# A change to a kernel

A Trainium2 kernel in Tile for eight cores. Each change is traced through the code before it is run; then its result is given, and at the end why.

## The reference

~~~python
import numpy as np
import jax
import jax.numpy as jnp
def _softmax(x, axis=-1):
    return jax.nn.softmax(x, axis=axis)
def _gelu(x):
    return jax.nn.gelu(x, approximate=True)
def _silu(x):
    return jax.nn.silu(x)
def _sigmoid(x):
    return jax.nn.sigmoid(x)
def _layernorm(x, axis=-1, eps=1e-5):
    m = jnp.mean(x, axis=axis, keepdims=True)
    v = jnp.var(x, axis=axis, keepdims=True)
    return (x - m) / jnp.sqrt(v + eps)
def _scatter_add(tgt, idx, src, axis=0):
    return tgt.at[idx].add(src)
def _segment_sum(src, seg, n):
    return jax.ops.segment_sum(src, seg, n)
kernel_name = 'mk_adj_preln_d2_adj_512_1dd73d'
def setup_float32(seed: int = 0):
    np.random.seed(seed)
    _w = jnp.asarray
    def _rec_inputs():
        import jax
        import jax.numpy as jnp
        _gk = jax.random.key(0)
        x = -0.0005207 + 1.001 * jax.random.normal(jax.random.fold_in(_gk, 1), (128, 128, 512), jnp.float32)
        _a = jax.random.bernoulli(jax.random.fold_in(_gk, 2), 0.0625, (128, 128, 128))
        _a = jnp.logical_or(_a, jnp.eye(128, dtype=bool))
        _af = _a.astype(jnp.float32)
        adj = _af
        return x, adj
    x, adj = _rec_inputs()
    def _L0_gnn_setup():
        import jax, jax.numpy as jnp
        import numpy as np
        N = 4096
        F_IN = 512
        UNITS = 64
        HEADS = 8
        NEG_BIG = -10000000000.0
        key = jax.random.key(0)
        ks = jax.random.split(key, 7)
        X = jax.random.normal(ks[0], (1, N, F_IN), dtype=jnp.float32)
        A = (jax.random.uniform(ks[1], (1, N, N)) < 0.008).astype(jnp.float32)
        A = jnp.maximum(A, jnp.eye(N, dtype=jnp.float32)[None])
        glorot = lambda k, shp: jax.random.uniform(k, shp, jnp.float32, -1.0, 1.0) * jnp.sqrt(6.0 / (shp[-2] + shp[-1]))
        W = glorot(ks[2], (HEADS, F_IN, UNITS))
        b = jnp.zeros((HEADS, UNITS), dtype=jnp.float32)
        a_self = glorot(ks[3], (HEADS, UNITS, 1))[..., 0]
        a_neigh = glorot(ks[4], (HEADS, UNITS, 1))[..., 0]
        return {'X': X, 'A': A, 'W': W, 'b': b, 'a_self': a_self, 'a_neigh': a_neigh}
    _L0_gnn_all = _L0_gnn_setup()
    _L0_gnn_in = {k: v for k, v in _L0_gnn_all.items() if k in ('W', 'b', 'a_self', 'a_neigh', )}
    del _L0_gnn_all
    def _L1_gnn_setup():
        import jax, jax.numpy as jnp
        import numpy as np
        EPS_LN = 1e-05
        def hypergraph_conv(x, adj, W, b):
            N, C, _ = adj.shape
            H = (adj != 0).astype(x.dtype)
            w = adj.reshape(N, -1)[:, :C]
            xw = jnp.einsum('ncd,hd->nch', x, W)
            Dn = jnp.einsum('nce,ne->nc', H, w)
            Dn = jnp.where(Dn > 0, 1.0 / Dn, 0.0)
            Be = H.sum(axis=1)
            Be = jnp.where(Be > 0, 1.0 / Be, 0.0)
            m = Be[:, :, None] * jnp.einsum('nce,nch->neh', H, xw)
            out = Dn[:, :, None] * jnp.einsum('nce,neh->nch', H, m)
            return out + b
        def layer_norm(x, g, b):
            mu = jnp.mean(x, axis=-1, keepdims=True)
            var = jnp.var(x, axis=-1, keepdims=True)
            return (x - mu) * jax.lax.rsqrt(var + EPS_LN) * g + b
        key = jax.random.key(0)
        ks = jax.random.split(key, 4)
        N, C, Din, Dh, Dout = (16, 1024, 512, 1024, 512)
        x = jax.random.normal(ks[0], (N, C, Din), dtype=jnp.float32)
        adj = jax.random.uniform(ks[1], (N, C, C), dtype=jnp.float32, minval=0.1, maxval=1.0)
        W1 = jax.random.normal(ks[2], (Dh, Din), dtype=jnp.float32) * (1.0 / np.sqrt(Din))
        b1 = jnp.zeros((Dh,), dtype=jnp.float32)
        gamma = jnp.ones((Dh,), dtype=jnp.float32)
        beta = jnp.zeros((Dh,), dtype=jnp.float32)
        W2 = jax.random.normal(ks[3], (Dout, Dh), dtype=jnp.float32) * (1.0 / np.sqrt(Dh))
        b2 = jnp.zeros((Dout,), dtype=jnp.float32)
        return {'x': x, 'adj': adj, 'W1': W1, 'b1': b1, 'gamma': gamma, 'beta': beta, 'W2': W2, 'b2': b2}
    _L1_gnn_all = _L1_gnn_setup()
    _L1_gnn_in = {k: v for k, v in _L1_gnn_all.items() if k in ('W1', 'b1', 'gamma', 'beta', 'W2', 'b2', )}
    del _L1_gnn_all
    return {
        "x": x,
        "adj": adj,
        "L0_gnn_W": _L0_gnn_in["W"],
        "L0_gnn_b": _L0_gnn_in["b"],
        "L0_gnn_a_self": _L0_gnn_in["a_self"],
        "L0_gnn_a_neigh": _L0_gnn_in["a_neigh"],
        "L1_gnn_W1": _L1_gnn_in["W1"],
        "L1_gnn_b1": _L1_gnn_in["b1"],
        "L1_gnn_gamma": _L1_gnn_in["gamma"],
        "L1_gnn_beta": _L1_gnn_in["beta"],
        "L1_gnn_W2": _L1_gnn_in["W2"],
        "L1_gnn_b2": _L1_gnn_in["b2"],
    }
def reference_float32(x, adj, L0_gnn_W, L0_gnn_b, L0_gnn_a_self, L0_gnn_a_neigh, L1_gnn_W1, L1_gnn_b1, L1_gnn_gamma, L1_gnn_beta, L1_gnn_W2, L1_gnn_b2):
    import jax
    import jax.numpy as jnp
    def _L0_gnn_ref(X, A, W, b, a_self, a_neigh):
        import jax, jax.numpy as jnp
        import numpy as np
        N = 4096
        F_IN = 512
        UNITS = 64
        HEADS = 8
        NEG_BIG = -10000000000.0
        feats = jnp.einsum('bnf,hfu->bhnu', X, W)
        e_self = jnp.einsum('bhnu,hu->bhn', feats, a_self)
        e_neigh = jnp.einsum('bhnu,hu->bhn', feats, a_neigh)
        dense = e_self[..., :, None] + e_neigh[..., None, :]
        dense = jax.nn.leaky_relu(dense, negative_slope=0.2)
        dense = dense + NEG_BIG * (1.0 - A[:, None, :, :])
        att = jax.nn.softmax(dense, axis=-1)
        out = jnp.einsum('bhij,bhju->bhiu', att, feats) + b[None, :, None, :]
        out = out.transpose(0, 2, 1, 3).reshape(X.shape[0], X.shape[1], HEADS * UNITS)
        return jax.nn.relu(out)
    def _L1_gnn_ref(x, adj, W1, b1, gamma, beta, W2, b2):
        import jax, jax.numpy as jnp
        import numpy as np
        EPS_LN = 1e-05
        def hypergraph_conv(x, adj, W, b):
            N, C, _ = adj.shape
            H = (adj != 0).astype(x.dtype)
            w = adj.reshape(N, -1)[:, :C]
            xw = jnp.einsum('ncd,hd->nch', x, W)
            Dn = jnp.einsum('nce,ne->nc', H, w)
            Dn = jnp.where(Dn > 0, 1.0 / Dn, 0.0)
            Be = H.sum(axis=1)
            Be = jnp.where(Be > 0, 1.0 / Be, 0.0)
            m = Be[:, :, None] * jnp.einsum('nce,nch->neh', H, xw)
            out = Dn[:, :, None] * jnp.einsum('nce,neh->nch', H, m)
            return out + b
        def layer_norm(x, g, b):
            mu = jnp.mean(x, axis=-1, keepdims=True)
            var = jnp.var(x, axis=-1, keepdims=True)
            return (x - mu) * jax.lax.rsqrt(var + EPS_LN) * g + b
        h = jax.nn.relu(hypergraph_conv(x, adj, W1, b1))
        h = layer_norm(h, gamma, beta)
        y = hypergraph_conv(h, adj, W2, b2)
        return y + x
    h = jnp.maximum(_layernorm(x, axis=-1), 0.0)
    x = x + _L0_gnn_ref(h, adj, L0_gnn_W, L0_gnn_b, L0_gnn_a_self, L0_gnn_a_neigh)
    h = jnp.maximum(_layernorm(x, axis=-1), 0.0)
    x = x + _L1_gnn_ref(h, adj, L1_gnn_W1, L1_gnn_b1, L1_gnn_gamma, L1_gnn_beta, L1_gnn_W2, L1_gnn_b2)
    return x
_drawn_inputs = setup_float32
def setup_float32(seed=0):
    import zlib
    import numpy as np
    out = dict(_drawn_inputs(seed))
    spreads = {'L0_gnn_b': (0.0, 0.1),
     'L1_gnn_b1': (0.0, 0.1),
     'L1_gnn_gamma': (1.0, 0.2),
     'L1_gnn_beta': (0.0, 0.1),
     'L1_gnn_b2': (0.0, 0.359)}
    factors = {'L0_gnn_a_self': 3.605}
    for name, (base, spread) in spreads.items():
        noise = np.random.default_rng([zlib.crc32(name.encode()), seed]).standard_normal(out[name].shape)
        drawn = base * np.exp(spread * noise) if base else spread * noise
        out[name] = jnp.asarray(drawn.astype(out[name].dtype))
    for name, factor in factors.items():
        out[name] = (out[name] * factor).astype(out[name].dtype)
    return out
def setup_inputs():
    return {k: jnp.asarray(v).astype(jnp.bfloat16) for k, v in setup_float32(0).items()}
def reference(**inputs):
    out = reference_float32(**{k: v.astype(jnp.float32) for k, v in inputs.items()})
    return jax.tree.map(lambda v: v.astype(jnp.bfloat16), out)
~~~

## The kernel

This version passes the check below. Parts that the changes do not touch are left out, as marked.

~~~python
import random
import concourse.bass as bass
from concourse import mybir
from concourse.libnrt import PhysicalAddress
from concourse.kernels.custom_comms.operand import get_peer_info
F32 = mybir.dt.float32
BF = mybir.dt.bfloat16
ALU = mybir.AluOpType
AF = mybir.ActivationFunctionType
ENG = mybir.EngineType
PSUM = bass.MemoryType.PSUM
DRAM = bass.MemoryType.DRAM
G = 2
NB = 8
NG = 16
NH = 8
U = 64
HB = 22.8
def input_shard_spec():
    sh = ("core_a", "core_b", "hbm")
    return {"x": (sh, None, None), "adj": (sh, None, None), "L1_gnn_W1": (sh, None), "L1_gnn_W2": (sh, None)}
def _chip_core(arm, rank):
    base = arm.logical - arm.logical % 8
    chip = arm.pa.phys - arm.pa.phys % 8
    for q in range(8):
        pa = PhysicalAddress.from_phys(chip + q)
        if pa.to_logical() == base + rank:
            return pa
    raise AssertionError("no such rank")
class Buf:
    def __init__(self, cls):
        self.cls, self.t, self.writers, self.readers, self.left = cls, None, [], [], 0
class Op:
    def __init__(self, i, eng, dur, fn, due, dma, after, alt):
        self.i, self.eng, self.dur, self.fn, self.due, self.dma, self.after = i, eng, dur, fn, due, dma, after
        self.alts = [(eng, dur, fn), *alt]
        self.deps, self.users, self.bufs, self.start, self.end = set(), [], [], None, None
        self.also, self.behind, self.rank = (), (), None
class Plan:
    LAT = 170
    COLD = 62
    def __init__(self, horizon, penalty, seed, spread):
        self.rng, self.spread = random.Random(seed), spread
        self.ops, self.slots, self.due, self.horizon, self.penalty = [], {}, 0, horizon, penalty
    def cls(self, name, tiles):
        self.slots[name] = [(0, t) for t in tiles]
    def buf(self, cls=None, t=None):
        b = Buf(cls)
        b.t = t
        return b
    def op(self, eng, dur, fn, r=(), w=(), dma=0, after=0, alt=()):
        o = Op(len(self.ops), eng, dur, fn, self.due, dma, after, alt)
        for b in r:
            o.deps.update(b.writers)
        for b in w:
            o.deps.update(b.readers)
        for b in r:
            b.readers.append(o)
        for b in w:
            b.writers.append(o)
        o.bufs = list({id(b): b for b in (*r, *w)}.values())
        for b in o.bufs:
            b.left += 1
        o.deps.discard(o)
        self.ops.append(o)
        return o
    def run(self):
# ... lines 68 to 75 left out
        for o in ops:
            o.lst += self.rng.randint(0, self.spread)
            if o.rank is not None:
                o.lst = o.rank
        free, dma_free, dma_ends, order = {}, 0, [], []
        pending = sorted(ops, key=lambda o: (o.lst, o.i))
        while pending:
            best = None
            for o in pending:
                if best is not None and o.lst - self.horizon > best[0][0]:
                    break
                if any(d.end is None for d in o.deps) or any(d.start is None for d in o.behind):
                    continue
                need = {}
                for b in o.bufs:
                    if b.cls and b.t is None:
                        need[b.cls] = need.get(b.cls, 0) + 1
                if any(len(self.slots[c]) < k for c, k in need.items()):
                    continue
                base = max(0, o.lst - self.horizon, *[free.get(e, 0) for e in o.also], *[d.start + d.dur for d in o.behind])
                if o.dma and len(dma_ends) >= 8 and o.eng == "SP":
                    base = max(base, dma_ends[-8])
                for c, k in need.items():
                    base = max(base, sorted(x[0] for x in self.slots[c])[k - 1])
                pick = None
                for eng, dur, fn in o.alts:
                    t = max(base, free.get(eng, 0))
                    cold = self.COLD * dur // 100 if eng == "PE" and t < 15000 else 0
                    for d in o.deps:
                        t = max(t, d.end + (130 if d.eng == eng and not d.dma else self.LAT))
                    if pick is None or t + dur + self.penalty < pick[0] + pick[1]:
                        pick = (t, dur + cold, eng, fn)
                key = (pick[0], o.lst, o.i)
                if best is None or key < best[0]:
                    best = (key, pick, o)
            assert best is not None, "plan is stuck"
            o = best[2]
            t, o.dur, o.eng, o.fn = best[1]
            for b in o.bufs:
                if b.cls and b.t is None:
                    q = self.slots[b.cls]
                    q.sort(key=lambda x: x[0])
                    b.t = q.pop(0)[1]
            o.start = t
            for e in (o.eng, *o.also):
                free[e] = t + o.dur
            if o.dma:
                dma_free = max(t + o.dur + 1400, dma_free) + o.dma
                o.end = dma_free + 500 + o.after
                if o.eng == "SP":
                    dma_ends.append(o.end)
            else:
                o.end = t + o.dur + o.after
            pending.remove(o)
            for b in o.bufs:
                b.left -= 1
                if b.left == 0 and b.cls:
                    end = max(x.end for x in (*b.readers, *b.writers))
                    self.slots[b.cls].append((end + self.LAT, b.t))
            order.append(o)
        order.sort(key=lambda o: (o.start, o.i))
        return order
def kernel(tc, ins, outs):
    nc = tc.nc
    out = outs[0]
    te, ve, se, po, sy = nc.tensor, nc.vector, nc.scalar, nc.gpsimd, nc.sync
    x, adj = ins["x"], ins["adj"]
    W, b0 = ins["L0_gnn_W"], ins["L0_gnn_b"]
    a_s, a_n = ins["L0_gnn_a_self"], ins["L0_gnn_a_neigh"]
    W1, b1 = ins["L1_gnn_W1"], ins["L1_gnn_b1"]
    gam, bet = ins["L1_gnn_gamma"], ins["L1_gnn_beta"]
    W2, b2 = ins["L1_gnn_W2"], ins["L1_gnn_b2"]
    recv = [nc.dram_tensor(f"recv_buf{b}", [8, G if b < NB - 1 else 1, 128, 512], BF, kind="Internal") for b in range(NB + 1)]
    from contextlib import ExitStack
    with ExitStack() as es:
        cp = es.enter_context(tc.tile_pool(name="const", bufs=1))
        dp = es.enter_context(tc.tile_pool(name="dram", bufs=1, space=DRAM))
        pp = es.enter_context(tc.tile_pool(name="psum", bufs=1, space=PSUM))
        START = 10000
        PER = 13000
        HZ = 60000
        PEN = 700
        SEED = 0
        BOOST = 0
        SPREAD = 0
        SEND = 6000
        SPREAD2 = 75.0 ** 2 / 2
        p = Plan(HZ, PEN, SEED, SPREAD)
        op = p.op
        def ring(name, shape, dt, n):
            p.cls(name, [cp.tile(shape, dt, name=f"{name}{i}") for i in range(n)])
        pts = [pp.tile([128, 1024], BF, name=f"pt{i}") for i in range(2)]
        pss = [pp.tile([128, 512], F32, name=f"ps{i}") for i in range(6)]
        p.cls("pt", pts)
        p.cls("ps", pss)
        p.cls("td", [dp.tile([16, 128], BF, name=f"td{i}") for i in range(3)])
        ring("st", [128, 6], F32, 4)
        ring("mv", [128, G, 2], F32, 8)
        ring("ve", [128, G], F32, 8)
        ring("rs", [128, G], F32, 8)
        ring("nm", [128, G], F32, 8)
        ring("hn", [128, 512], BF, 4)
        ring("hT", [128, 4, 128], BF, 8)
        ring("sz", [128, G, NH], F32, 3)
        ring("sd", [128, G, NH], F32, 3)
        ring("sq", [128, G, NH], BF, 8)
        ring("tt", [128, G, NH], BF, 4)
        ring("tT", [16, 128], BF, 3)
        ring("T", [128, G, NH, 128], BF, 5)
        ring("V2", [128, G, NH, U + 1], BF, 8)
        ring("P", [128, NH, 128], BF, 5)
        ring("ri", [128, 4], F32, 4)
        ring("t", [128, 2, 4, 64], BF, 3)
        ring("x1", [128, 512], BF, 10)
        ring("h2", [128, 512], BF, 6)
        ring("mht", [128, 4, G, 128], BF, 3)
        ring("ss", [128, 4, G], F32, 3)
        ring("a2", [128, G, NH], F32, 8)
        ring("sm", [128, G], F32, 3)
        ring("s2", [128, G], F32, 3)
        ring("xw", [128, 512], BF, 4)
        ring("y", [128, G, 512], BF, 4)
        ring("ci", [128, 2, 2, G], F32, 3)
        ring("cz", [128, 2, G], F32, 3)
        ring("HD", [128, G, 128], BF, 2)
        ring("HDT", [128, G, 128], BF, 2)
        junk = cp.tile([128, 128], BF, name="junk")
        ajunk = cp.tile([128, 512], BF, name="ajunk")
        rts = [cp.tile([128, 8, G, 130], BF, name=f"r{i}") for i in range(3)]
        p.cls("r", rts)
        def const(name, shape, dt=BF):
            return p.buf(t=cp.tile(shape, dt, name=name))
        ident, ones, mean1 = const("ident", [128, 128]), const("ones", [128, 128]), const("mean1", [128, 128])
        half, mhalf = const("half", [128, 16], F32), const("mhalf", [128, 4], F32)
        ablk = const("ablk", [128, 4, 16])
        xt = [cp.tile([128, n, 512], BF, name=f"xt{i}") for i, n in enumerate((2, 2, 4, 4, 4))]
        xb = [p.buf(t=xt[0]), p.buf(t=xt[1])] + [p.buf(t=xt[2 + i // 2][:, 2 * (i % 2):2 * (i % 2) + 2, :]) for i in range(6)]
        ht = [cp.tile([128, n, 128], BF, name=f"ht{i}") for i, n in enumerate((2, 14))]
        H = [p.buf(t=ht[0])] + [p.buf(t=ht[1][:, 2 * i:2 * i + 2, :]) for i in range(7)]
        HT = [const(f"HT{b}", [128, G, 128]) for b in range(NB)]
        MT = [const(f"MT{b}", [128, G, 128]) for b in range(NB)]
        rows = const("rows", [32, 128])
        Wsb = const("Wsb", [128, 4, 512])
        WT = [const(f"WT{t}", [128, 512]) for t in range(4)]
        W1l, W2l = const("W1l", [128, 512]), const("W2l", [64, 1024])
        gmr, btr = const("gmr", [64, 1024]), const("btr", [64, 1024])
        w2f, w2g, w2b = const("w2f", [64, 1024], F32), const("w2g", [64, 1024]), const("w2b", [64, 1024])
        msum, bsum = const("msum", [64, 1], F32), const("bsum", [64, 1], F32)
        bcol = const("bcol", [64, 128])
        wmine = const("wmine", [128, 1088])
        wall = const("wall", [128, 8, 1088])
        B0, B2 = const("B0", [128, 512]), const("B2", [128, 512])
        Va, Gb = const("Va", [128, 4, 16]), const("Gb", [128, 16], F32)
        cols = const("cols", [128, 24])
        vpn, vsq, g2 = const("vpn", [128, 4, 16], F32), const("vsq", [128, 4, 16]), const("g2", [128, 16], F32)
        rinit = p.buf()
        p.due = 10 ** 6
        op("POOL", 60, lambda: po.memset(ident.t[:], 0.0), w=[ident])
        op("POOL", 240, lambda: po.affine_select(out=ident.t[:], in_=ident.t[:], compare_op=ALU.not_equal, fill=1.0, base=0,
                                                 pattern=[[-1, 128]], channel_multiplier=1), r=[ident], w=[ident])
        op("DVE", 60, lambda: ve.memset(ones.t[:], 1.0), w=[ones])
        op("DVE", 60, lambda: ve.memset(mean1.t[:], 1.0 / 128), w=[mean1])
        op("DVE", 60, lambda: ve.memset(half.t[:], 0.5), w=[half])
        op("DVE", 60, lambda: ve.memset(mhalf.t[:], -0.5), w=[mhalf])
        op("DVE", 60, lambda: ve.memset(ablk.t[:], 0.0), w=[ablk])
        loads = []
        def load_x(i, first, n):
            o = op("SP", 380, lambda: sy.dma_start(out=xt[i][:], in_=x[first:first + n, :, :].rearrange("g p f -> p g f")),
                   w=xb[first // 2:(first + n) // 2], dma=380 * n)
            o.rank = -5000 + 1000 * first
            loads.append(o)
        def load_h(i, first, n):
            o = op("SP", 380, lambda: sy.dma_start(out=ht[i][:], in_=adj[first:first + n, :, :].rearrange("g p e -> p g e")),
                   w=H[first // 2:(first + n) // 2], dma=185 * n)
            o.rank = -3000 + 1000 * first
            loads.append(o)
        def load_rows(lo, hi, src):
            op("SP", 380, lambda: sy.dma_start(out=rows.t[lo:hi, :], in_=src), w=[rows], dma=30)
# ... lines 254 to 263 left out
        for k in range(4):
            op("SP", 380, lambda k=k: sy.dma_start(out=Wsb.t[:, k, :].rearrange("p (h u) -> p h u", h=NH),
                                                   in_=W[:, k * 128:(k + 1) * 128, :].rearrange("h p u -> p h u")), w=[Wsb], dma=740)
        op("SP", 380, lambda: sy.dma_start(out=B0.t[:], in_=b0[:, :].flatten().partition_broadcast(128)), w=[B0], dma=400)
        op("SP", 380, lambda: sy.dma_start(out=W2l.t[:], in_=W2[:, :]), w=[W2l], dma=400)
        for d, v in ((gmr, gam), (btr, bet)):
            op("SP", 380, lambda d=d, v=v: sy.dma_start(out=d.t[:], in_=v[:].partition_broadcast(64)), w=[d], dma=400)
        op("SP", 380, lambda: sy.dma_start(out=W1l.t[:], in_=W1[:, :]), w=[W1l], dma=400)
        op("SP", 380, lambda: sy.dma_start(out=B2.t[:], in_=b2[:].partition_broadcast(128)), w=[B2], dma=400)
        ps = p.buf("pt")
        op("PE", 66, lambda: te.transpose(ps.t[:, 0:32], rows.t[:], ident.t[0:32, 0:32]), r=[rows, ident], w=[ps])
        def f_ablk(ps=ps):
            ab = ablk.t[:].rearrange("p t c -> p (t c)")
            for h2 in range(2):
                for i in range(2):
                    ve.tensor_copy(ab[64 * h2:64 * h2 + 64, 8 * i + h2::18], ps.t[64 * h2:64 * h2 + 64, 4 * i:4 * i + 4])
            ve.tensor_copy(cols.t[:], ps.t[:, 8:32])
        op("DVE", 400, f_ablk, r=[ps, ablk], w=[ablk, cols])
        def transposes(dst, srcs):
            ps = p.buf("pt")
            def f():
                for k, s in enumerate(srcs[1]):
                    te.transpose(ps.t[:, k * 128:(k + 1) * 128], s(), ident.t[:])
            op("PE", 66 * len(srcs[1]), f, r=[srcs[0], ident], w=[ps])
            n = 128 * len(srcs[1])
            op("ACT", 480, lambda: se.copy(dst[1](), ps.t[:, 0:n]), r=[ps], w=[dst[0]],
               alt=[("DVE", 370, lambda: ve.tensor_copy(dst[1](), ps.t[:, 0:n]))])
        for t in range(4):
            transposes((WT[t], lambda t=t: WT[t].t[:]),
                       (Wsb, [lambda k=k, t=t: Wsb.t[:, k, t * 128:(t + 1) * 128] for k in range(4)]))
        psv = p.buf("ps")
        def f_va():
            for k in range(4):
                for t in range(4):
                    te.matmul(psv.t[:, 16 * k:16 * k + 16], WT[t].t[:, k * 128:(k + 1) * 128], ablk.t[:, t, :], start=t == 0, stop=t == 3)
        op("PE", 420, f_va, r=[*WT, ablk], w=[psv])
        op("ACT", 200, lambda: se.copy(Va.t[:].rearrange("p k c -> p (k c)"), psv.t[:, 0:64]), r=[psv], w=[Va])
        def f_vsq():
            v = psv.t[:, 0:64].rearrange("p (k c) -> p k c", k=4)
            ve.tensor_scalar(vpn.t[:, :, 0:8], v[:, :, 8:16], 0.0, None, ALU.max)
            ve.tensor_scalar(vpn.t[:, :, 8:16], v[:, :, 8:16], 0.0, None, ALU.min)
            ve.tensor_tensor(vsq.t[:], vpn.t[:], vpn.t[:], ALU.mult)
        op("DVE", 300, f_vsq, r=[psv], w=[vpn, vsq])
        psg = p.buf("ps")
        def f_nrm():
            for k in range(4):
                te.matmul(psg.t[:, 0:16], ones.t[:], vsq.t[:, k, :], start=k == 0, stop=k == 3)
        op("PE", 110, f_nrm, r=[vsq, ones], w=[psg])
        op("DVE", 70, lambda: ve.tensor_scalar(g2.t[:], psg.t[:, 0:16], HB * HB, None, ALU.mult), r=[psg], w=[g2])
        op("POOL", 1600, lambda: po.tensor_tensor(Gb.t[:, 0:8], g2.t[:, 0:8], half.t[:, 0:8], ALU.pow), r=[g2, half], w=[Gb])
        wide = const("wide", [128, 1], mybir.dt.int32)
        wsum, wmax = const("wsum", [128, NH], F32), const("wmax", [128, 1], F32)
        op("DVE", 70, lambda: ve.tensor_tensor(wsum.t[:], g2.t[:, 0:8], g2.t[:, 8:16], ALU.add), r=[g2], w=[wsum])
        op("DVE", 70, lambda: ve.tensor_reduce(wmax.t[:], wsum.t[:], mybir.AxisListType.X, ALU.max), r=[wsum], w=[wmax])
        op("DVE", 70, lambda: ve.tensor_scalar(wide.t[:], wmax.t[:], SPREAD2, None, ALU.is_gt), r=[wmax], w=[wide])
        fh, fhT = cp.tile([128, 512], BF, name="fh"), cp.tile([128, 4, 128], BF, name="fhT")
        fst, fmv, frs = cp.tile([128, 6], F32, name="fst"), cp.tile([128, 2], F32, name="fmv"), cp.tile([128, 2], F32, name="frs")
        fid, fneg = cp.tile([128, 128], F32, name="fid"), cp.tile([128, 128], F32, name="fneg")
        fv, fe = cp.tile([128, 512], BF, name="fv"), cp.tile([128, 16], F32, name="fe")
        fs, fp, fpT = cp.tile([128, 4, 128], F32, name="fs"), cp.tile([128, 4, 128], BF, name="fp"), cp.tile([128, 4, 128], BF, name="fpT")
        fm, fr, fo = cp.tile([128, 4], F32, name="fm"), cp.tile([128, 4], F32, name="fr"), cp.tile([128, 4, 64], F32, name="fo")
        def exact_attention(xg, hg):
            ve.bn_stats(fst[:], xg)
            ve.bn_aggr(fmv[:], fst[:])
            ve.tensor_scalar(frs[:, 0:1], fmv[:, 1:2], 1e-5, None, ALU.add)
            po.tensor_tensor(frs[:, 1:2], frs[:, 0:1], mhalf.t[:, 0:1], ALU.pow)
            ve.tensor_scalar(fh[:], xg, fmv[:, 0:1], frs[:, 1:2], ALU.subtract, ALU.mult)
            for k in range(4):
                te.transpose(pts[0][:, k * 128:(k + 1) * 128], fh[:, k * 128:(k + 1) * 128], ident.t[:])
            ve.tensor_scalar(fhT[:].rearrange("p k c -> p (k c)"), pts[0][:, 0:512], 0.0, None, ALU.max)
            for k in range(4):
                te.matmul(pss[0][:, 0:16], fhT[:, k, :], Va.t[:, k, :], start=k == 0, stop=k == 3)
            ve.tensor_copy(fe[:], pss[0][:, 0:16])
            for k in range(4):
                te.matmul(pss[1][:], fhT[:, k, :], Wsb.t[:, k, :], start=k == 0, stop=False)
            te.matmul(pss[1][:], mean1.t[:], B0.t[:], start=False, stop=True)
            ve.tensor_copy(fv[:], pss[1][:])
            ve.tensor_scalar(fneg[:], hg, -1.0, 1e10, ALU.add, ALU.mult)
            for a in range(2):
                sq = pss[2][:].rearrange("p (h j) -> p h j", h=4)
                for h in range(4):
                    te.matmul(sq[:, h, :], fe[:, 8 + 4 * a + h:9 + 4 * a + h].to_broadcast([128, 128]), fid[:], start=True, stop=True)
                ve.tensor_tensor(fs[:], sq, fe[:, 4 * a:4 * a + 4].unsqueeze(2).to_broadcast([128, 4, 128]), ALU.add)
                ve.scalar_tensor_tensor(fs[:], fs[:], 0.2, fs[:], ALU.mult, ALU.max)
                ve.tensor_tensor(fs[:], fs[:], fneg[:].unsqueeze(1).to_broadcast([128, 4, 128]), ALU.add)
                ve.tensor_reduce(fm[:], fs[:], mybir.AxisListType.X, ALU.max)
                ve.tensor_tensor(fs[:], fs[:], fm[:].unsqueeze(2).to_broadcast([128, 4, 128]), ALU.subtract)
                se.activation(fp[:], fs[:], AF.Exp)
                ve.tensor_reduce(fr[:], fp[:], mybir.AxisListType.X, ALU.add)
                ve.reciprocal(fr[:], fr[:])
                for h in range(4):
                    te.transpose(pts[1][:, h * 128:(h + 1) * 128], fp[:, h, :], ident.t[:])
                ve.tensor_copy(fpT[:].rearrange("p h i -> p (h i)"), pts[1][:, 0:512])
                for h in range(4):
                    te.matmul(pss[3][:, 64 * h:64 * h + 64], fpT[:, h, :], fv[:, 256 * a + 64 * h:256 * a + 64 * h + 64], start=True, stop=True)
                ve.tensor_tensor(fo[:], pss[3][:, 0:256].rearrange("p (h u) -> p h u", h=4), fr[:].unsqueeze(2).to_broadcast([128, 4, 64]), ALU.mult)
                xh = xg[:, 256 * a:256 * a + 256]
                ve.scalar_tensor_tensor(xh, fo[:].rearrange("p h u -> p (h u)"), 0.0, xh, ALU.max, ALU.add)
        def f_guard():
            w = nc.values_load(wide.t[0:1, 0:1], engines=(ENG.PE, ENG.DVE, ENG.Activation, ENG.Pool), min_val=0, max_val=1)
            with tc.If(w > 0):
                ve.tensor_copy(fid[:], ident.t[:])
                for n in range(NG):
                    exact_attention(xb[n // 2].t[:, n % 2, :], H[n // 2].t[:, n % 2, :])
                for c in (Va, Gb, Wsb, B0):
                    ve.memset(c.t[:], 0.0)
        guard = op("PE", 1500, f_guard, r=[wide, Va, Gb, ident, mean1, mhalf], w=[Va, Gb])
        guard.also, guard.behind = ("DVE", "ACT", "POOL"), loads
        Wg, B0g = p.buf(t=Wsb.t), p.buf(t=B0.t)
        Wg.writers, B0g.writers = [*Wsb.writers, guard], [*B0.writers, guard]
        transposes((wmine, lambda: wmine.t[:, 0:512]), (W1l, [lambda k=k: W1l.t[:, k * 128:(k + 1) * 128] for k in range(4)]))
        op("POOL", 400, lambda: [po.memset(t[:, :, :, 128:129], 1.0) for t in rts], w=[rinit])
        for src, dst, acc in ((gmr, w2f, msum), (btr, w2b, bsum)):
            op("DVE", 1140, lambda src=src, dst=dst, acc=acc: ve.scalar_tensor_tensor(dst.t[:], W2l.t[:], 1.0, src.t[:], ALU.mult, ALU.mult, accum_out=acc.t[:]), r=[W2l, src], w=[dst, acc])
        op("DVE", 70, lambda: ve.tensor_scalar(msum.t[:], msum.t[:], -1.0 / 1024, None, ALU.mult), r=[msum], w=[msum])
        op("DVE", 660, lambda: ve.tensor_scalar(w2g.t[:], w2f.t[:], msum.t[:], None, ALU.add), r=[w2f, msum], w=[w2g])
        op("DVE", 110, lambda: ve.tensor_copy(bcol.t[:], bsum.t[:].to_broadcast([64, 128])), r=[bsum], w=[bcol])
        psc = p.buf("pt")
        op("PE", 600, lambda: [te.transpose(psc.t[:, 64 * k:64 * k + 64], w2g.t[:, k * 128:(k + 1) * 128], ident.t[0:64, 0:64]) for k in range(8)], r=[w2g, ident], w=[psc])
        op("ACT", 480, lambda: se.copy(wmine.t[:, 512:1024], psc.t[:, 0:512]), r=[psc], w=[wmine],
           alt=[("DVE", 370, lambda: ve.tensor_copy(wmine.t[:, 512:1024], psc.t[:, 0:512]))])
        psb = p.buf("ps")
        op("PE", 160, lambda: te.matmul(psb.t[:, 0:64], bcol.t[:], ident.t[0:64, 0:64], start=True, stop=True), r=[bcol, ident], w=[psb])
        op("ACT", 130, lambda: se.copy(wmine.t[:, 1024:1088], psb.t[:, 0:64]), r=[psb], w=[wmine])
        def f_share():
            cc.remote_dma_broadcast_einops(wall.t[:], wmine.t[:], remote_sem=cc.sems[NB + 1], repeat="R p f -> S p R f")
            cc.wait_inc(cc.sems[NB + 1], 16, acquire=[wall.t[:]])
        op("POOL", 1000, f_share, r=[wmine], w=[wall], dma=6200, after=1500)
        W1T = lambda k, t: wall.t[:, t, 128 * k:128 * k + 128]
        W2c = lambda k: wall.t[:, :, 512 + 64 * k:576 + 64 * k]
        BW = lambda: wall.t[:, :, 1024:1088]
        def v8(b):
            return b.t[:].rearrange("p (r f) -> p r f", r=8)
        def rstd_of(mv):
            vb, rs, nm = p.buf("ve"), p.buf("rs"), p.buf("nm")
            op("DVE", 65, lambda: ve.tensor_scalar(vb.t[:], mv.t[:, :, 1], 1e-5, None, ALU.add), r=[mv], w=[vb])
            op("POOL", 665, lambda: po.tensor_tensor(rs.t[:], vb.t[:], mhalf.t[:, 0:G], ALU.pow), r=[vb, mhalf], w=[rs])
            op("DVE", 70, lambda: ve.scalar_tensor_tensor(nm.t[:], mv.t[:, :, 0], -1.0, rs.t[:], ALU.mult, ALU.mult), r=[mv, rs], w=[nm])
            return rs, nm
        def stats(src, ap, mv, g):
            st = p.buf("st")
            kind = []
            def f_dve():
                kind.append(0)
                ve.bn_stats(st.t[:], ap())
            def f_act():
                kind.append(1)
                se.activation(ajunk[:], ap(), AF.Copy, scale=1.0 / 512, accum_out=st.t[:, 0:1])
                se.activation(ajunk[:], ap(), AF.Square, scale=512 ** -0.5, accum_out=st.t[:, 1:2])
            def f_fin():
                if kind[0]:
                    ve.tensor_tensor(st.t[:, 2:3], st.t[:, 0:1], st.t[:, 0:1], ALU.mult)
                    ve.tensor_copy(mv.t[:, g, 0:1], st.t[:, 0:1])
                    ve.tensor_tensor(mv.t[:, g, 1:2], st.t[:, 1:2], st.t[:, 2:3], ALU.subtract)
                else:
                    ve.bn_aggr(mv.t[:, g, :], st.t[:])
            op("DVE", 605, f_dve, r=[src], w=[st], alt=[("ACT", 1240, f_act)])
            op("DVE", 75, f_fin, r=[st], w=[st, mv])
        def operators(b):
            op("DVE", 140, lambda: ve.tensor_scalar(H[b].t[:], H[b].t[:], 0.0, None, ALU.not_equal), r=[H[b]], w=[H[b]])
            ps = p.buf("pt")
            op("PE", 132, lambda: [te.transpose(ps.t[:, g * 128:(g + 1) * 128], H[b].t[:, g, :], ident.t[:]) for g in range(G)], r=[H[b], ident], w=[ps])
            op("ACT", 265, lambda: se.copy(HT[b].t[:], ps.t[:, 0:256].rearrange("p (g e) -> p g e", g=G)), r=[ps], w=[HT[b]])
            pc, ci = p.buf("ps"), p.buf("ci")
            def f():
                for g in range(G):
                    n = b * G + g
                    te.matmul(pc.t[:, g:g + 1], H[b].t[:, g, :], ones.t[:, 0:1], start=True, stop=True)
                    te.matmul(pc.t[:, G + g:G + g + 1], HT[b].t[:, g, :], cols.t[:, 8 + n:9 + n], start=True, stop=True)
            op("PE", 110, f, r=[H[b], HT[b], ones, cols], w=[pc])
            cz = p.buf("cz")
            v = lambda: pc.t[:, 0:2 * G].rearrange("p (a g) -> p a g", a=2)
            op("DVE", 71, lambda: ve.tensor_scalar(cz.t[:], v(), 0.0, None, ALU.is_gt), r=[pc], w=[cz])
            op("DVE", 71, lambda: ve.tensor_scalar(ci.t[:, 1], v(), 1e-30, None, ALU.max), r=[pc], w=[ci])
            op("DVE", 90, lambda: ve.reciprocal(ci.t[:, 1], ci.t[:, 1]), r=[ci], w=[ci])
            op("DVE", 71, lambda: ve.tensor_tensor(ci.t[:, 1], ci.t[:, 1], cz.t[:], ALU.mult), r=[ci, cz], w=[ci])
            HD, HDT = p.buf("HD"), p.buf("HDT")
            op("POOL", 620, lambda: po.tensor_tensor(HD.t[:], H[b].t[:], ci.t[:, 1, 1, :].unsqueeze(2).to_broadcast([128, G, 128]), ALU.mult), r=[H[b], ci], w=[HD])
            ps2 = p.buf("pt")
            op("PE", 132, lambda: [te.transpose(ps2.t[:, g * 128:(g + 1) * 128], HD.t[:, g, :], ident.t[:]) for g in range(G)], r=[HD, ident], w=[ps2])
            op("DVE", 340, lambda: ve.tensor_tensor(HDT.t[:], ps2.t[:, 0:256].rearrange("p (g e) -> p g e", g=G),
                                                    ci.t[:, 1, 0, :].unsqueeze(2).to_broadcast([128, G, 128]), ALU.mult), r=[ps2, ci], w=[HDT])
            pm = p.buf("ps")
            op("PE", 132, lambda: [te.matmul(pm.t[:, g * 128:(g + 1) * 128], HT[b].t[:, g, :], HDT.t[:, g, :], start=True, stop=True) for g in range(G)], r=[HT[b], HDT], w=[pm])
            op("ACT", 265, lambda: se.copy(MT[b].t[:], pm.t[:, 0:256].rearrange("p (g e) -> p g e", g=G)), r=[pm], w=[MT[b]])
        def phase_a1(b):
# ... lines 450 to 455 left out
            for g in range(G):
                hn, hT, ps = p.buf("hn"), p.buf("hT"), p.buf("pt")
                hTs.append(hT)
                op("ACT", 707, lambda g=g, hn=hn: se.activation(hn.t[:], xb[b].t[:, g, :], AF.Identity, bias=nm.t[:, g:g + 1], scale=rs.t[:, g:g + 1]), r=[xb[b], rs, nm], w=[hn],
                   alt=[("DVE", 340, lambda g=g, hn=hn: ve.tensor_scalar(hn.t[:], xb[b].t[:, g, :], rs.t[:, g:g + 1], nm.t[:, g:g + 1], ALU.mult, ALU.add))])
                op("PE", 264, lambda hn=hn, ps=ps: [te.transpose(ps.t[:, k * 128:(k + 1) * 128], hn.t[:, k * 128:(k + 1) * 128], ident.t[:]) for k in range(4)], r=[hn, ident], w=[ps])
                op("ACT", 480, lambda hT=hT, ps=ps: se.activation(hT.t[:], ps.t[:, 0:512].rearrange("p (k c) -> p k c", k=4), AF.Relu), r=[ps], w=[hT],
                   alt=[("DVE", 370, lambda hT=hT, ps=ps: ve.tensor_scalar(hT.t[:], ps.t[:, 0:512].rearrange("p (k c) -> p k c", k=4), 0.0, None, ALU.max))])
                op("PE", 110, lambda g=g, hT=hT: [te.matmul(pe.t[:, 16 * g:16 * g + 16], hT.t[:, k, :], Va.t[:, k, :], start=k == 0, stop=k == 3) for k in range(4)], r=[hT, Va], w=[pe])
            z, d, q, tt, V2 = p.buf("sz"), p.buf("sd"), p.buf("sq"), p.buf("tt"), p.buf("V2")
            v = lambda: pe.t[:, 0:16 * G].rearrange("p (g c) -> p g c", g=G)
            Gbc = lambda: Gb.t[:, 0:8].unsqueeze(1).to_broadcast([128, G, NH])
            op("DVE", 85, lambda: ve.tensor_tensor(z.t[:], v()[:, :, 0:8], Gbc(), ALU.add), r=[pe, Gb], w=[z])
            op("DVE", 85, lambda: ve.tensor_tensor(d.t[:], v()[:, :, 8:16], Gbc(), ALU.subtract), r=[pe, Gb], w=[d])
            op("DVE", 77, lambda: ve.tensor_scalar(z.t[:], z.t[:], 0.0, -0.8, ALU.max, ALU.mult), r=[z], w=[z])
            op("ACT", 110, lambda: se.activation(tt.t[:], z.t[:], AF.Exp), r=[z], w=[tt])
            op("ACT", 110, lambda: se.activation(q.t[:], d.t[:], AF.Exp, scale=0.8), r=[d], w=[q])
# ... lines 473 to 475 left out
            if b == 0:
                T = tt
            else:
                pst, tT, td, T = p.buf("pt"), p.buf("tT"), p.buf("td"), p.buf("T")
                op("PE", 66, lambda: te.transpose(pst.t[0:16, 0:128], tt.t[:].rearrange("p g h -> p (g h)"), ident.t[:]), r=[tt, ident], w=[pst])
                op("DVE", 130, lambda: ve.tensor_copy(tT.t[:], pst.t[0:16, 0:128]), r=[pst], w=[tT])
                op("SP", 400, lambda: sy.dma_start(out=td.t[:], in_=tT.t[:]), r=[tT], w=[td], dma=50)
                op("SP", 400, lambda: sy.dma_start(out=T.t[:].rearrange("p g h i -> p (g h i)"),
                                                   in_=td.t[:].rearrange("a i -> (a i)").partition_broadcast(128)), r=[td], w=[T], dma=1600)
            for g in range(G):
                ps = p.buf("ps")
                def f(g=g, ps=ps):
                    for k in range(4):
                        te.matmul(ps.t[:], hTs[g].t[:, k, :], Wsb.t[:, k, :], start=k == 0, stop=False)
                    te.matmul(ps.t[:], mean1.t[:], B0.t[:], start=False, stop=True)
                op("PE", 1320, f, r=[hTs[g], Wg, mean1, B0g], w=[ps])
                op("DVE", 620, lambda g=g, ps=ps: ve.tensor_tensor(V2.t[:, g, :, 0:U], ps.t[:].rearrange("p (h u) -> p h u", h=NH),
                                                                  a2.t[:, g, :].unsqueeze(2).to_broadcast([128, NH, U]), ALU.mult), r=[ps, a2], w=[V2],
                   alt=[("ACT", 1600, lambda g=g, ps=ps: [se.activation(V2.t[:, g, h, 0:U], ps.t[:, U * h:U * h + U], AF.Copy, scale=a2.t[:, g, h:h + 1]) for h in range(NH)])])
            return T, q, V2
        def phase_a2(b, T, q, V2):
            mv = p.buf("mv")
            x1s, h2s = [], []
            for g in range(G):
                P, t, x1 = p.buf("P"), p.buf("t"), p.buf("x1")
                x1s.append(x1)
                if b == 0:
                    for a in range(2):
                        pq = p.buf("ps")
                        op("PE", 264, lambda g=g, a=a, pq=pq: [te.matmul(pq.t[:, 128 * h:128 * h + 128], T.t[:, g, 4 * a + h:4 * a + h + 1].to_broadcast([128, 128]), ident.t[:], start=True, stop=True) for h in range(4)], r=[T, ident], w=[pq])
                        op("DVE", 602, lambda g=g, a=a, P=P, pq=pq: ve.tensor_tensor(P.t[:, 4 * a:4 * a + 4, :], pq.t[:].rearrange("p (h i) -> p h i", h=4),
                                                                                q.t[:, g, 4 * a:4 * a + 4].unsqueeze(2).to_broadcast([128, 4, 128]), ALU.max), r=[pq, q], w=[P])
                else:
                    op("DVE", 1137, lambda g=g, P=P: ve.tensor_tensor(P.t[:], T.t[:, g], q.t[:, g, :].unsqueeze(2).to_broadcast([128, NH, 128]), ALU.max), r=[T, q], w=[P])
                op("DVE", 602, lambda g=g, P=P: ve.tensor_tensor(P.t[:], P.t[:], HT[b].t[:, g, :].unsqueeze(1).to_broadcast([128, NH, 128]), ALU.mult), r=[P, HT[b]], w=[P],
                   alt=[("POOL", 2200, lambda g=g, P=P: po.tensor_tensor(P.t[:], P.t[:], HT[b].t[:, g, :].unsqueeze(1).to_broadcast([128, NH, 128]), ALU.mult))])
                for a in range(2):
                    ps, ri = p.buf("ps"), p.buf("ri")
                    def f(g=g, a=a, P=P, ps=ps):
                        for h in range(4):
                            te.matmul(ps.t[:, 65 * h:65 * h + 65], P.t[:, 4 * a + h, :], V2.t[:, g, 4 * a + h, :], start=True, stop=True)
# ... lines 517 to 541 left out
                def f(t=t, ps=ps):
                    for k in range(4):
                        te.matmul(ps.t[:, 0:256], W1T(k, t), mht.t[:, k].rearrange("p g c -> p (g c)"), start=k == 0, stop=k == 3)
# ... lines 545 to 547 left out
            def f():
                for g in range(G):
                    for k in range(8):
                        te.matmul(pg.t[:, 129 * g:129 * g + 129], r.t[:, k, g, 0:128], r.t[:, k, g, 0:129], start=k == 0, stop=k == 7)
# ... lines 552 to 565 left out
                def f(g=g, pw=pw):
                    for k in range(8):
                        te.matmul(pw.t[:], r.t[:, k, g, 0:128], W2c(k), start=k == 0, stop=k == 7)
# ... lines 569 to 581 left out
            def f_out():
                sy.dma_start(out=out[o0:o0 + n, :, :].rearrange("g p f -> p g f"), in_=y.t[:, lo:hi])
            def f_send():
                for arm in tc.SwitchCoreId([ENG.Pool], n=128):
                    rank = arm.logical % 8
                    if rank:
                        to = _chip_core(arm, 0)
                        info = get_peer_info(arm.pa, to)
                        cc.remote_dma(recv[s][rank].rearrange("g p f -> p g f"), y.t[:, lo:hi],
                                      remote_sem=cc.sems[s], pid=info.peer_pid, routing_id=info.peer_routing_id, dma_engine_mask=info.peer_dma_mask)
                    else:
                        cc.wait_entry_barrier(synchronizes=[recv[s][0]])
            def f_collect():
                for arm in tc.SwitchCoreId([ENG.Pool, ENG.SP], n=128):
                    if arm.logical % 8 == 0:
                        inc = 0
                        for rank in range(1, 8):
                            info = get_peer_info(_chip_core(arm, rank), arm.pa)
                            inc += bin(info.peer_dma_mask).count("1")
                        cc.wait_inc(cc.sems[s], inc, acquire=[recv[s][:]])
                        ov = out.rearrange("(r g) p f -> r g (p f)", g=NG)[1:8, o0:o0 + n].rearrange("r g e -> r (g e)")
                        sy.dma_start(out=ov.rearrange("r (c e) -> r c e", c=128), in_=recv[s][1:8].rearrange("r g p f -> r (g p f)").rearrange("r (c e) -> r c e", c=128))
# ... lines 604 to 621 left out
~~~

## The check

Each version is built for the chip and then run in the instruction-level simulator with its race detector on. The run must end, and the outputs must be finite and agree with the reference within bounds. A version can fail by a data race, a semaphore race, a deadlock, NaN or inf, wrong values, a read of memory that it has not written, or a refusal by the build. The simulator fills memory that was never written with NaN and refuses most reads of bytes that still belong to an earlier tile. Tile gives a tile its slot at its first write; tiles of one tag take their slots in the order in which the code first writes them, while other ready work may be reordered; a deadlock over slots is found when the kernel is built.

## Change 1, to the kernel above

~~~diff
--- before.py
+++ after.py
@@ -159,15 +159,13 @@
         BOOST = 0
         SPREAD = 0
         SEND = 6000
-        SPREAD2 = 75.0 ** 2 / 2
+        SPREAD2 = -1.0
         p = Plan(HZ, PEN, SEED, SPREAD)
         op = p.op
         def ring(name, shape, dt, n):
             p.cls(name, [cp.tile(shape, dt, name=f"{name}{i}") for i in range(n)])
-        pts = [pp.tile([128, 1024], BF, name=f"pt{i}") for i in range(2)]
-        pss = [pp.tile([128, 512], F32, name=f"ps{i}") for i in range(6)]
-        p.cls("pt", pts)
-        p.cls("ps", pss)
+        p.cls("pt", [pp.tile([128, 1024], BF, name=f"pt{i}") for i in range(2)])
+        p.cls("ps", [pp.tile([128, 512], F32, name=f"ps{i}") for i in range(6)])
         p.cls("td", [dp.tile([16, 128], BF, name=f"td{i}") for i in range(3)])
         ring("st", [128, 6], F32, 4)
         ring("mv", [128, G, 2], F32, 8)
@@ -175,7 +173,7 @@
         ring("rs", [128, G], F32, 8)
         ring("nm", [128, G], F32, 8)
         ring("hn", [128, 512], BF, 4)
-        ring("hT", [128, 4, 128], BF, 8)
+        ring("hT", [128, 4, 128], BF, 16)
         ring("sz", [128, G, NH], F32, 3)
         ring("sd", [128, G, NH], F32, 3)
         ring("sq", [128, G, NH], BF, 8)
@@ -322,6 +320,7 @@
         fv, fe = cp.tile([128, 512], BF, name="fv"), cp.tile([128, 16], F32, name="fe")
         fs, fp, fpT = cp.tile([128, 4, 128], F32, name="fs"), cp.tile([128, 4, 128], BF, name="fp"), cp.tile([128, 4, 128], BF, name="fpT")
         fm, fr, fo = cp.tile([128, 4], F32, name="fm"), cp.tile([128, 4], F32, name="fr"), cp.tile([128, 4, 64], F32, name="fo")
+        fpt, fps = p.buf("pt"), p.buf("ps")
         def exact_attention(xg, hg):
             ve.bn_stats(fst[:], xg)
             ve.bn_aggr(fmv[:], fst[:])
@@ -329,18 +328,18 @@
             po.tensor_tensor(frs[:, 1:2], frs[:, 0:1], mhalf.t[:, 0:1], ALU.pow)
             ve.tensor_scalar(fh[:], xg, fmv[:, 0:1], frs[:, 1:2], ALU.subtract, ALU.mult)
             for k in range(4):
-                te.transpose(pts[0][:, k * 128:(k + 1) * 128], fh[:, k * 128:(k + 1) * 128], ident.t[:])
-            ve.tensor_scalar(fhT[:].rearrange("p k c -> p (k c)"), pts[0][:, 0:512], 0.0, None, ALU.max)
+                te.transpose(fpt.t[:, k * 128:(k + 1) * 128], fh[:, k * 128:(k + 1) * 128], ident.t[:])
+            ve.tensor_scalar(fhT[:].rearrange("p k c -> p (k c)"), fpt.t[:, 0:512], 0.0, None, ALU.max)
             for k in range(4):
-                te.matmul(pss[0][:, 0:16], fhT[:, k, :], Va.t[:, k, :], start=k == 0, stop=k == 3)
-            ve.tensor_copy(fe[:], pss[0][:, 0:16])
+                te.matmul(fps.t[:, 0:16], fhT[:, k, :], Va.t[:, k, :], start=k == 0, stop=k == 3)
+            ve.tensor_copy(fe[:], fps.t[:, 0:16])
             for k in range(4):
-                te.matmul(pss[1][:], fhT[:, k, :], Wsb.t[:, k, :], start=k == 0, stop=False)
-            te.matmul(pss[1][:], mean1.t[:], B0.t[:], start=False, stop=True)
-            ve.tensor_copy(fv[:], pss[1][:])
+                te.matmul(fps.t[:], fhT[:, k, :], Wsb.t[:, k, :], start=k == 0, stop=False)
+            te.matmul(fps.t[:], mean1.t[:], B0.t[:], start=False, stop=True)
+            ve.tensor_copy(fv[:], fps.t[:])
             ve.tensor_scalar(fneg[:], hg, -1.0, 1e10, ALU.add, ALU.mult)
             for a in range(2):
-                sq = pss[2][:].rearrange("p (h j) -> p h j", h=4)
+                sq = fps.t[:].rearrange("p (h j) -> p h j", h=4)
                 for h in range(4):
                     te.matmul(sq[:, h, :], fe[:, 8 + 4 * a + h:9 + 4 * a + h].to_broadcast([128, 128]), fid[:], start=True, stop=True)
                 ve.tensor_tensor(fs[:], sq, fe[:, 4 * a:4 * a + 4].unsqueeze(2).to_broadcast([128, 4, 128]), ALU.add)
@@ -352,11 +351,11 @@
                 ve.tensor_reduce(fr[:], fp[:], mybir.AxisListType.X, ALU.add)
                 ve.reciprocal(fr[:], fr[:])
                 for h in range(4):
-                    te.transpose(pts[1][:, h * 128:(h + 1) * 128], fp[:, h, :], ident.t[:])
-                ve.tensor_copy(fpT[:].rearrange("p h i -> p (h i)"), pts[1][:, 0:512])
+                    te.transpose(fpt.t[:, h * 128:(h + 1) * 128], fp[:, h, :], ident.t[:])
+                ve.tensor_copy(fpT[:].rearrange("p h i -> p (h i)"), fpt.t[:, 0:512])
                 for h in range(4):
-                    te.matmul(pss[3][:, 64 * h:64 * h + 64], fpT[:, h, :], fv[:, 256 * a + 64 * h:256 * a + 64 * h + 64], start=True, stop=True)
-                ve.tensor_tensor(fo[:], pss[3][:, 0:256].rearrange("p (h u) -> p h u", h=4), fr[:].unsqueeze(2).to_broadcast([128, 4, 64]), ALU.mult)
+                    te.matmul(fps.t[:, 64 * h:64 * h + 64], fpT[:, h, :], fv[:, 256 * a + 64 * h:256 * a + 64 * h + 64], start=True, stop=True)
+                ve.tensor_tensor(fo[:], fps.t[:, 0:256].rearrange("p (h u) -> p h u", h=4), fr[:].unsqueeze(2).to_broadcast([128, 4, 64]), ALU.mult)
                 xh = xg[:, 256 * a:256 * a + 256]
                 ve.scalar_tensor_tensor(xh, fo[:].rearrange("p h u -> p (h u)"), 0.0, xh, ALU.max, ALU.add)
         def f_guard():
@@ -367,7 +366,7 @@
                     exact_attention(xb[n // 2].t[:, n % 2, :], H[n // 2].t[:, n % 2, :])
                 for c in (Va, Gb, Wsb, B0):
                     ve.memset(c.t[:], 0.0)
-        guard = op("PE", 1500, f_guard, r=[wide, Va, Gb, ident, mean1, mhalf], w=[Va, Gb])
+        guard = op("PE", 1900, f_guard, r=[wide, Va, Gb, ident, mean1, mhalf], w=[Va, Gb, fpt, fps])
         guard.also, guard.behind = ("DVE", "ACT", "POOL"), loads
         Wg, B0g = p.buf(t=Wsb.t), p.buf(t=B0.t)
         Wg.writers, B0g.writers = [*Wsb.writers, guard], [*B0.writers, guard]
~~~

### Trace

1. The hunks, in order.
 - `SPREAD2 = -1.0` alters the threshold behind `wide`.
 - `pts` and `pss` lose their names; classes `pt` (2 tiles) and `ps` (6 banks) keep the same tiles.
 - `hT` goes from 8 to 16 tiles of 4·128·2 = 1024 B.
 - `fpt, fps` are new plan buffers.
 - In `exact_attention`, `pts[0]`, `pts[1]` become `fpt.t`, and `pss[0..3]` become `fps.t`.
 - `guard` lasts 1900 in the plan and writes `fpt, fps` too. No semaphore changes.

2. The threshold. `wide` is `wmax > SPREAD2`, and `wmax` is the maximum of sums of squares times HB², so it is at least 0. `0 > -1` gives 1 on every core. `min_val=0, max_val=1` admits it, so the body of `tc.If(w > 0)` always runs. Its arithmetic now decides the output.

3. Are the names resolved? A search for `pts[` and `pss[` finds uses only in `exact_attention`, all replaced. `fpt.t` and `fps.t` are read inside `f_guard`. In `run`, `b.t = q.pop(0)[1]` is set when the op is picked. The printed lines only collect `fn`; its calling is left out, but every other ring buffer in the file is read the same late way, through `ps.t` in lambdas. Resolved by the `w=[Va, Gb, fpt, fps]` entry.

4. Can another op lose PSUM data to the guard? Both buffers have only one op, so `left` goes 1 to 0 and the slot returns at guard's end + 170. The guard takes a slot no earlier than its previous holder's release, because `base` is raised to the slot time, and emission sorts by `start`. No transposed block lies between its writer and reader in the guard's bank.

5. Can the plan get stuck, since the guard now competes for `pt`? The holders to fear are ops that take a slot and wait for the guard. `pe` is first taken by the matmul that reads `Va`, hence after the guard; `pst` and the V2 `ps` likewise. The normalised transpose takes `pt`, released by the copy into `hT`. An `hT` is held until the `Va` matmul and the `Wsb` matmul, both behind the guard. There are NB·G = 8·2 = 16 of them. With 8, two transposes could hold both `pt` slots waiting for a ninth and tenth `hT`; with 16, every copy finds a tile. `operators`, `psc`, the WT blocks and `psb` release without the guard. `mv`, `ve`, `rs`, `nm` have 8 each for 8 blocks. No cycle remains.

6. SBUF space, as growth is 8192 B per partition. Summed with 32 B rounding:
 - Rings `st` to `HDT`: 111584, of which `hT` 16384, `T` 20480, `V2` 16640, `P` 10240, `x1` 10240, `y` 8192.
 - `junk`, `ajunk` 1280 and `r` 12480: 125344.
 - `ident` to `ablk`: 126336. `xt` 16384, `ht` 4096, `HT` and `MT` 8192: 155008.
 - `rows`, `Wsb`, `WT`, `W1l`, `W2l`, `gmr`, `btr`: 170624.
 - `w2f`, `w2g`, `w2b`, `msum`, `bsum`, `bcol`, `wmine`, `wall`, `B0`, `B2`: 200768.
 - `Va` to `wmax`: 201568. The f tiles, 9440: 211008.
 The Trainium skill's page "SBUF — State Buffer" gives about 208 KiB usable. The margin is about 1,800 B: tight, but it fits by the printed tiles. PSUM remains 2 + 6 = 8 banks of 2 KiB.

7. One trip of `exact_attention`, n = 0. `fh` is the normalised x; four BF transposes fill `fpt` columns 0–511; relu goes to `fhT`. Four matmuls accumulate `fps[:, 0:16]`, and `fe` copies them. Then a group with `start=k == 0` over all 512 columns adds four products and the bias through `mean1` (128 · 1/128 · b), and `fv` copies it. For a = 0, four matmuls each write 128 columns with `start=True`. Does a later start destroy an earlier head? The "PSUM — Partial Sum Buffer" page says it clears bits over the bank, not data, and nothing accumulates afterwards, so all four stand. Reusing one bank makes each next writer wait for the reader; these are accesses to one tile, which Tile tracks. The last trip, n = 15, a = 1, differs only in columns 256–511.

8. Is the formula the reference's? The broadcast column times `fid` yields e_neigh[j] on every row i. Adding `fe[:, 4a..]` gives e_self[i]. `max(0.2 v, v)` is leaky relu; `(A-1)·1e10` masks. Row max, Exp, row sum, reciprocal follow. The transposed weights multiply `fv`, scaled by `fr`; `max(·, 0) + xh` writes x in place. `xh` is an xb view, so the residual is in place. Only one PSUM operand appears per vector instruction.

9. Who writes `B0`, `Wsb` and H before the guard? H and x loads are in `behind`, so they are emitted earlier. `Wsb` precedes through WT, `psv`, `Va`. `B0` has no edge to the guard: could its load come after, giving unwritten reads and an undone memset? It depends on nothing, and the plan picks the op with the earliest start; SP's backlog is a score of 380-unit issues, each held at most until the planned end of the eighth SP DMA before it (`dma_ends[-8]`), while the guard waits for W loads, transposes, `f_va`, `f_vsq`, norms and a 1600 power. B0 therefore starts well earlier, though its `lst` computation is left out. DMA completion is then awaited through Tile's tracked access.

10. After the guard. `Va`, `Gb`, `Wsb`, `B0` are zero. `z = d = 0`, `tt = q = exp(0) = 1`; `ps` is 0, so V2's features are 0. P is the adjacency, with self-loops, so the denominator is positive (the `a2` line is left out). The attention term is 0, and x1 is the updated x. Is x1's read of `xb` after the update? It needs V2, which needs `Wg`, whose writers include `guard`. An `hn` made from old statistics and new x is finite, and multiplied by zero weights.

11. H may already hold the `not_equal` result when the guard reads it: adj is 0 or 1, so values agree either way.

12. Weighing: no certain fault was found. The riskiest new access is `fpt.t` in the now always-run body, closed by `w=[Va, Gb, fpt, fps]` and the 16 `hT` tiles. Residual doubt lies in the SBUF margin and the unseen order of B0's load. The forecast is a pass.

Verdict before the run: it passes the check (chance of passing: 80 in 100).

### Result

The version passed the check.

## Why change 1 passed

A near version gave wrong values:

~~~text
AssertionError: relative error 2.011369e+01 > 2e-2
assert 20.113686673066805 < 0.02
~~~

From that version to this one (the hunks that bear on the fault; one other is left out):

~~~diff
--- before.py
+++ after.py
@@ -176,5 +174,5 @@
         ring("nm", [128, G], F32, 8)
         ring("hn", [128, 512], BF, 4)
-        ring("hT", [128, 4, 128], BF, 8)
+        ring("hT", [128, 4, 128], BF, 16)
         ring("sz", [128, G, NH], F32, 3)
         ring("sd", [128, G, NH], F32, 3)
@@ -323,4 +321,5 @@
         fs, fp, fpT = cp.tile([128, 4, 128], F32, name="fs"), cp.tile([128, 4, 128], BF, name="fp"), cp.tile([128, 4, 128], BF, name="fpT")
         fm, fr, fo = cp.tile([128, 4], F32, name="fm"), cp.tile([128, 4], F32, name="fr"), cp.tile([128, 4, 64], F32, name="fo")
+        fpt, fps = p.buf("pt"), p.buf("ps")
         def exact_attention(xg, hg):
             ve.bn_stats(fst[:], xg)
@@ -330,16 +329,16 @@
             ve.tensor_scalar(fh[:], xg, fmv[:, 0:1], frs[:, 1:2], ALU.subtract, ALU.mult)
             for k in range(4):
-                te.transpose(pts[0][:, k * 128:(k + 1) * 128], fh[:, k * 128:(k + 1) * 128], ident.t[:])
-            ve.tensor_scalar(fhT[:].rearrange("p k c -> p (k c)"), pts[0][:, 0:512], 0.0, None, ALU.max)
+                te.transpose(fpt.t[:, k * 128:(k + 1) * 128], fh[:, k * 128:(k + 1) * 128], ident.t[:])
+            ve.tensor_scalar(fhT[:].rearrange("p k c -> p (k c)"), fpt.t[:, 0:512], 0.0, None, ALU.max)
             for k in range(4):
-                te.matmul(pss[0][:, 0:16], fhT[:, k, :], Va.t[:, k, :], start=k == 0, stop=k == 3)
-            ve.tensor_copy(fe[:], pss[0][:, 0:16])
+                te.matmul(fps.t[:, 0:16], fhT[:, k, :], Va.t[:, k, :], start=k == 0, stop=k == 3)
+            ve.tensor_copy(fe[:], fps.t[:, 0:16])
             for k in range(4):
-                te.matmul(pss[1][:], fhT[:, k, :], Wsb.t[:, k, :], start=k == 0, stop=False)
-            te.matmul(pss[1][:], mean1.t[:], B0.t[:], start=False, stop=True)
-            ve.tensor_copy(fv[:], pss[1][:])
+                te.matmul(fps.t[:], fhT[:, k, :], Wsb.t[:, k, :], start=k == 0, stop=False)
+            te.matmul(fps.t[:], mean1.t[:], B0.t[:], start=False, stop=True)
+            ve.tensor_copy(fv[:], fps.t[:])
             ve.tensor_scalar(fneg[:], hg, -1.0, 1e10, ALU.add, ALU.mult)
             for a in range(2):
-                sq = pss[2][:].rearrange("p (h j) -> p h j", h=4)
+                sq = fps.t[:].rearrange("p (h j) -> p h j", h=4)
                 for h in range(4):
                     te.matmul(sq[:, h, :], fe[:, 8 + 4 * a + h:9 + 4 * a + h].to_broadcast([128, 128]), fid[:], start=True, stop=True)
@@ -353,9 +352,9 @@
                 ve.reciprocal(fr[:], fr[:])
                 for h in range(4):
-                    te.transpose(pts[1][:, h * 128:(h + 1) * 128], fp[:, h, :], ident.t[:])
-                ve.tensor_copy(fpT[:].rearrange("p h i -> p (h i)"), pts[1][:, 0:512])
+                    te.transpose(fpt.t[:, h * 128:(h + 1) * 128], fp[:, h, :], ident.t[:])
+                ve.tensor_copy(fpT[:].rearrange("p h i -> p (h i)"), fpt.t[:, 0:512])
                 for h in range(4):
-                    te.matmul(pss[3][:, 64 * h:64 * h + 64], fpT[:, h, :], fv[:, 256 * a + 64 * h:256 * a + 64 * h + 64], start=True, stop=True)
-                ve.tensor_tensor(fo[:], pss[3][:, 0:256].rearrange("p (h u) -> p h u", h=4), fr[:].unsqueeze(2).to_broadcast([128, 4, 64]), ALU.mult)
+                    te.matmul(fps.t[:, 64 * h:64 * h + 64], fpT[:, h, :], fv[:, 256 * a + 64 * h:256 * a + 64 * h + 64], start=True, stop=True)
+                ve.tensor_tensor(fo[:], fps.t[:, 0:256].rearrange("p (h u) -> p h u", h=4), fr[:].unsqueeze(2).to_broadcast([128, 4, 64]), ALU.mult)
                 xh = xg[:, 256 * a:256 * a + 256]
                 ve.scalar_tensor_tensor(xh, fo[:].rearrange("p h u -> p (h u)"), 0.0, xh, ALU.max, ALU.add)
@@ -368,5 +367,5 @@
                 for c in (Va, Gb, Wsb, B0):
                     ve.memset(c.t[:], 0.0)
-        guard = op("PE", 1500, f_guard, r=[wide, Va, Gb, ident, mean1, mhalf], w=[Va, Gb])
+        guard = op("PE", 1900, f_guard, r=[wide, Va, Gb, ident, mean1, mhalf], w=[Va, Gb, fpt, fps])
         guard.also, guard.behind = ("DVE", "ACT", "POOL"), loads
         Wg, B0g = p.buf(t=Wsb.t), p.buf(t=B0.t)
~~~

`SPREAD2 = -1.0` makes `wide` 1, so `tc.If(w > 0)` always runs its body, which needs PSUM. The easiest break is that PSUM: the tiles are lent out by `Plan`, and Tile only orders accesses in the order written.

In the near version `exact_attention` wrote `pts[0]`, `pts[1]` and `pss[0]` to `pss[3]` directly, and `guard` declared only `w=[Va, Gb]`. The plan could therefore place the guard between another op's write of such a tile and its read. Each access is then in order, so there is no race, but the later read returns the guard's leftovers. The run printed "relative error 2.011369e+01 > 2e-2", finite and wrong. Which buffer was overwritten is not named. A block bound for `hT` would do no harm while finite, since `Va` and `Wsb` are zero after the guard, so a `pt` or `ps` holder of `operators`, or one bound for `wmine`, is likelier.

Here `w=[Va, Gb, fpt, fps]` makes `run` take one free slot of each class, raise `base` to its release time, and give it back only after the guard. This rule comes from the kernel's own planner code. The original kernel held the same raw names; its threshold `75.0 ** 2 / 2` likely left the body unexecuted on these inputs.

`hT` at 16 lets every pre-guard transpose drain, since `hT` tiles wait for `Wg`, which includes the guard. That 8 would end in "plan is stuck" is not run.

On a chip. No chip run of this version is shown, and a pass in the simulator leaves that open.

The trace in hindsight. The forecast was right. Step 4 decided it, with step 5: the guard owns its two slots until its end, and 16 `hT` tiles for 8·2 images let it obtain a `pt`.

Step 7 is false in "differs only in columns 256–511": n = 15, a = 1 also uses `fe` columns 4 to 7 and 12 to 15, and `xb[7]` and `H[7]` at index 1.

The byte sum recounts to 211008, margin about 1,800, for the printed tiles.

Step 9's order of the `B0` load was a guess, because the `lst` lines are left out, and step 10 rested on the unprinted `x1` and `a2` lines. The pass settles space, slots and values for this schedule in the simulator.

To carry over. When a conditional body that never ran becomes live, check that each scratch tile it writes that the kernel's own planner also lends to other ops is reserved there, because Tile keeps written order but does not know that a planned buffer is still in use. Then check that ops waiting for that body cannot hold all the slots it needs.
